# AdaLN block: sliding-window attention, then a top-two mixture of experts

A Trainium2 kernel in Tile, and a series of changes to it. Each change is traced through the code, then its result is given.

With D = 256, HD = 1024, FF = 1024 and E = 8, 131 steps `u` work through 16 groups of 256 tokens and 8 head pairs, interleaving projection, scores, softmax, values and output projection over TensorE, VectorE, ScalarE and GPSIMD; many operands are split into high and low fp32r parts. One `close` generator per group stores the residual to `of`, picks two experts per token and scatters the token's row into `xbuf`; `advance` steps these generators. In `xbuf`, rows 4096 to 5119 hold slots 0 to 127 of every expert, rows 2048 to 4095 hold slots 128 to 383, and rows 0 to 2047 hold slots 384 to 639. Items then load such rows, run the two expert layers and scatter-add into `of`. Tracked dependencies order the engines and DMAs in code order, and a tagged slot is given again only after every accessor of its earlier tile is done.

## The inputs

The reference program's inputs, by name, type and shape:

~~~text
L0_attn_x: float32 [2, 2048, 256]
L0_attn_Wqkv: float32 [256, 3072]
L0_attn_Wout: float32 [1024, 256]
L0_ffn_gate_w: float32 [8, 256]
L0_ffn_gate_b: float32 [8]
L0_ffn_W1: float32 [8, 256, 1024]
L0_ffn_b1: float32 [8, 1024]
L0_ffn_W2: float32 [8, 1024, 256]
L0_ffn_b2: float32 [8, 256]
L0_c: float32 [2, 256]
L0_wmod: float32 [256, 1536]
~~~

## The kernel

This version passes the check below.

~~~python
from contextlib import ExitStack
import concourse.bass as bass
import concourse.tile as tile
from concourse import mybir
from concourse._compat import with_exitstack
from concourse.masks import make_identity
FP = mybir.dt.float32
FR = mybir.dt.float32r
I32 = mybir.dt.int32
AF = mybir.ActivationFunctionType
ALU = mybir.AluOpType
AX = mybir.AxisListType
PSUM = bass.MemoryType.PSUM
DRAM = bass.MemoryType.DRAM
P = 128
EPS = 1e-5
MASKED = -1e30
LOG_TINY = -87.33654
BIG = 3.0e38
@with_exitstack
def adaln_block_kernel(
    ctx: ExitStack,
    tc: tile.TileContext,
    x: bass.AP,
    wqkv: bass.AP,
    wout: bass.AP,
    gate_w: bass.AP,
    gate_b: bass.AP,
    w1: bass.AP,
    b1: bass.AP,
    w2: bass.AP,
    b2: bass.AP,
    c: bass.AP,
    wmod: bass.AP,
    out: bass.AP,
):
    nc = tc.nc
    B, S, D = x.shape
    DH = 64
    H = wqkv.shape[1] // 3 // DH
    HD = H * DH
    E, _, FF = w1.shape
    CAP = 640
    KC = 2
    NSLOT = E * CAP
    T = B * S
    NT = T // P
    ND = D // P
    NP = H // 2
    NF = FF // P
    NB = CAP // P
    SBT = 2
    NG = NT // SBT
    GPB = S // P // SBT
    TS = SBT * P
    LOW = 1 + SBT
    assert NB == LOW + SBT
    QSCALE = DH ** -0.5
    ROW = D + 8
    TOK = D
    WGT = D + 2
    xf = x.rearrange("b s d -> (b s) d")
    of = out.rearrange("b s d -> (b s) d")
    dram = ctx.enter_context(tc.tile_pool(name="dram", bufs=1, space=DRAM))
    xbuf = [dram.tile([NSLOT, ROW], FP, name=f"xbuf{k}", tag=f"xbuf{k}") for k in range(KC)]
    const = ctx.enter_context(tc.tile_pool(name="const", bufs=1))
    bigw = ctx.enter_context(tc.tile_pool(name="bigw", bufs=1))
    stage = ctx.enter_context(tc.tile_pool(name="stage", bufs=2))
    ps = ctx.enter_context(tc.tile_pool(name="ps", bufs=2, space=PSUM))
    def bank(name):
        return ps.tile([P, 512], FP, tag="bank", name=name)
    ident = const.tile([P, P], FP, name="ident")
    rows = const.tile([P, B, 4, D], FP, name="rows")
    rowd = dram.tile([B, 4, D], FP, name="rowd", tag="rowd")
    b1T = const.tile([P, E * NF], FP, name="b1T")
    tri = const.tile([P, P], FP, name="tri")
    ones = const.tile([P, P], FP, name="ones")
    gwT = const.tile([P, ND, E], FP, name="gwT")
    gbias = const.tile([P, E], FP, name="gbias")
    rev = const.tile([P, E], FP, name="rev")
    pref = const.tile([P, NT + 1, KC, E], FP, name="pref")
    tokid = const.tile([P, NT], I32, name="tokid")
    eps = const.tile([P, SBT], FP, name="eps")
    mhalf = const.tile([P, SBT], FP, name="mhalf")
    xp = ctx.enter_context(tc.tile_pool(name="xp", bufs=3))
    cl = ctx.enter_context(tc.tile_pool(name="close", bufs=2))
    small = ctx.enter_context(tc.tile_pool(name="small", bufs=3))
    def split(hi, lo, raw, scale=None, eng=nc.vector):
        if scale is None:
            nc.scalar.copy(hi, raw)
            eng.tensor_tensor(lo, raw, hi, ALU.subtract)
        else:
            nc.scalar.mul(hi, raw, scale)
            nc.vector.scalar_tensor_tensor(lo, raw, scale, hi, ALU.mult, ALU.subtract)
    def load_split(hi, lo, src, shape, name, scale=None, pool=stage, eng=nc.vector):
        raw = pool.tile(shape, FP, tag="raw", name=f"raw_{name}", bufs=2)
        nc.sync.dma_start(out=raw, in_=src)
        split(hi, lo, raw, scale, eng)
    def load_expert(e, pool, tag):
        w = pool.tile([P, 2, ND * FF + NF * D], FR, tag=tag, name=f"we_{e}", bufs=1)
        wa = w[:, :, 0 : ND * FF].rearrange("p a (k f) -> p a k f", k=ND)
        wb = w[:, :, ND * FF :].rearrange("p a (k d) -> p a k d", k=NF)
        def pieces():
            for i in range(2):
                s = slice(i * FF // 2, (i + 1) * FF // 2)
                load_split(
                    wa[:, 0, :, s], wa[:, 1, :, s], w1[e, :, s].rearrange("(k p) f -> p k f", p=P),
                    [P, ND, FF // 2], f"w1_{e}_{i}",
                )
                yield
            for i in range(2):
                s = slice(i * NF // 2, (i + 1) * NF // 2)
                load_split(
                    wb[:, 0, s, :], wb[:, 1, s, :],
                    w2[e, i * FF // 2 : (i + 1) * FF // 2, :].rearrange("(k p) d -> p k d", p=P),
                    [P, NF // 2, D], f"w2_{e}_{i}",
                )
                yield
        return wa, wb, pieces()
    attn = ExitStack()
    aw = attn.enter_context(tc.tile_pool(name="attn_w", bufs=1))
    wq = bigw.tile([P, 2, ND, 3 * HD], FR, tag="big", name="wq")
    wo = aw.tile([P, 2, NP, D], FR, name="wo")
    mask = aw.tile([P, 2, 2 * P], FP, name="mask")
    kr = aw.tile([P, 2, NP, 2 * SBT, P], FR, name="kr")
    cols = aw.tile([P, 2, ND, B], FP, name="cols")
    def load_x(g):
        xg = xp.tile([P, SBT, D], FP, tag="x", name=f"x_{g}")
        nc.sync.dma_start(
            out=xg, in_=xf[g * TS : (g + 1) * TS, :].rearrange("(t p) d -> p t d", p=P)
        )
        return xg
    wk = attn.enter_context(tc.tile_pool(name="work", bufs=2, reuse_waits="tile"))
    psa = attn.enter_context(tc.tile_pool(name="psa", bufs=1, space=PSUM, reuse_waits="tile"))
    def norm_stats(src, name):
        mv = small.tile([P, SBT, 2], FP, tag="mv", name=f"mv_{name}")
        for t in range(SBT):
            st = small.tile([P, 6], FP, tag="st", name=f"st_{name}_{t}")
            nc.vector.bn_stats(st, src[:, t, :])
            nc.vector.bn_aggr(mv[:, t, :], st)
        ve = small.tile([P, SBT], FP, tag="ve", name=f"ve_{name}")
        nc.gpsimd.tensor_tensor(ve, mv[:, :, 1], eps, ALU.add)
        rs = small.tile([P, SBT], FP, tag="rs", name=f"rs_{name}")
        nc.gpsimd.tensor_tensor(rs, ve, mhalf, ALU.pow)
        return mv, rs
    def passes(out_, pairs, start=True, stop=True, **kw):
        last = len(pairs) - 1
        for n, ((ah, al), (bh, bl)) in enumerate(pairs):
            for i, (a, b) in enumerate(((ah, bh), (ah, bl), (al, bh))):
                nc.tensor.matmul(
                    out=out_, lhsT=a, rhs=b,
                    start=start and n == 0 and i == 0,
                    stop=stop and n == last and i == 2, **kw,
                )
    qs, vs, xs = {}, {}, {}
    def project(g):
        b = g // GPB
        xg = xs[g]
        mv, rs = norm_stats(xg, f"a{g}")
        yield
        z = wk.tile([P, SBT, D], FP, tag="t2", name=f"z_{g}")
        for t in range(SBT):
            nc.vector.tensor_scalar(
                z[:, t, :], xg[:, t, :], mv[:, t, 0:1], rs[:, t : t + 1],
                ALU.subtract, ALU.mult,
            )
        yield
        tp = bank(f"tp_h{g}")
        for k in range(ND):
            for t in range(SBT):
                nc.tensor.transpose(
                    tp[:, k * TS + t * P : k * TS + (t + 1) * P], z[:, t, k * P : (k + 1) * P], ident
                )
        hT = wk.tile([P, ND, TS], FP, tag="t2", name=f"hT_{g}")
        for k in range(ND):
            nc.vector.tensor_scalar(
                hT[:, k, :], tp[:, k * TS : (k + 1) * TS],
                cols[:, 1, k, b : b + 1], cols[:, 0, k, b : b + 1], ALU.mult, ALU.add,
            )
        hh = wk.tile([P, ND, TS], FR, tag="hh", name=f"hh_{g}", bufs=1)
        hl = wk.tile([P, ND, TS], FR, tag="hl", name=f"hl_{g}", bufs=1)
        split(hh, hl, hT)
        yield
        slot = (g % 2) * SBT
        for p2 in range(NP // 2):
            for i in range(2):
                pq = bank(f"pq_{g}_{p2}_{i}")
                for j in range(2):
                    f = slice(i * HD + (2 * p2 + j) * P, i * HD + (2 * p2 + j + 1) * P)
                    passes(
                        pq[:, j * TS : (j + 1) * TS],
                        [
                            ((wq[:, 0, k, f], wq[:, 1, k, f]), (hh[:, k, :], hl[:, k, :]))
                            for k in range(ND)
                        ],
                    )
                if i == 0:
                    qh = wk.tile([P, 2, TS], FR, tag="qh", name=f"qh_{g}_{p2}")
                    ql = wk.tile([P, 2, TS], FR, tag="ql", name=f"ql_{g}_{p2}")
                    qs[g, p2] = (qh, ql)
                    src, dh, dl = pq.rearrange("p (j t) -> p j t", j=2), qh, ql
                else:
                    src = pq.rearrange("p (j t n) -> p j t n", j=2, t=SBT)
                    dh, dl = (
                        kr[:, n, 2 * p2 : 2 * p2 + 2, slot : slot + SBT, :] for n in range(2)
                    )
                nc.scalar.copy(dh, src)
                nc.vector.tensor_tensor(dl, src, dh, ALU.subtract)
            yield
            t, hf = p2 % SBT, p2 // SBT
            pv = bank(f"pv_{g}_{t}_{hf}")
            f = slice(2 * HD + hf * 512, 2 * HD + (hf + 1) * 512)
            passes(
                pv,
                [
                    (
                        (hh[:, k, t * P : (t + 1) * P], hl[:, k, t * P : (t + 1) * P]),
                        (wq[:, 0, k, f], wq[:, 1, k, f]),
                    )
                    for k in range(ND)
                ],
            )
            v = wl.tile([P, 512], FP, tag=f"v{t}{hf}", name=f"v_{g}_{t}_{hf}", bufs=1 + t)
            nc.scalar.copy(v, pv)
            vs[g, t, hf] = v
            yield
    first = project(0)
    with tc.tile_pool(name="setup", bufs=1) as sp:
        cr = sp.tile([B * ND, P], FP, name="cr")
        nc.sync.dma_start(out=cr, in_=c.rearrange("b (k p) -> (b k) p", p=P))
        xs[0] = load_x(0)
        wm = sp.tile([P, ND, 6 * D], FP, name="wm")
        wmv = wmod.rearrange("(k p) f -> p k f", p=P)
        nc.sync.dma_start(out=wm[:, :, 0 : 2 * D], in_=wmv[:, :, 0 : 2 * D])
        gw = sp.tile([E, D], FP, name="gw")
        nc.scalar.dma_start(out=gw, in_=gate_w)
        b1r = sp.tile([E * NF, P], FP, name="b1r")
        nc.scalar.dma_start(out=b1r, in_=b1.rearrange("e (k p) -> (e k) p", p=P))
        nc.scalar.dma_start(
            out=gbias, in_=gate_b.rearrange("(a e) -> a e", a=1).to_broadcast([P, E])
        )
        make_identity(nc, ident)
        nc.gpsimd.memset(ones, 1.0)
        nc.gpsimd.affine_select(
            out=tri, in_=ones, pattern=[[1, P]], compare_op=ALU.is_gt, fill=0.0,
            base=0, channel_multiplier=-1,
        )
        zero = sp.tile([P, P], FP, name="zero")
        nc.gpsimd.memset(zero, 0.0)
        for i in range(2):
            nc.gpsimd.affine_select(
                out=mask[:, i, i * P : (i + 1) * P], in_=zero, pattern=[[1, P]],
                compare_op=ALU.is_gt, fill=MASKED, base=0, channel_multiplier=-1,
            )
            nc.gpsimd.affine_select(
                out=mask[:, i, (1 - i) * P : (2 - i) * P], in_=zero, pattern=[[-1, P]],
                compare_op=ALU.is_ge, fill=MASKED, base=0, channel_multiplier=1,
            )
        irev = sp.tile([P, E], I32, name="irev")
        nc.gpsimd.iota(irev, pattern=[[-P, E]], base=E * P, channel_multiplier=0)
        nc.vector.tensor_copy(rev, irev)
        nc.gpsimd.iota(tokid, pattern=[[P, NT]], base=0, channel_multiplier=1)
        nc.vector.memset(pref[:, 0, :, :], 0.0)
        nc.vector.memset(eps, EPS)
        nc.vector.memset(mhalf, -0.5)
        next(first)
        sg = sp.tile([B * ND, P], FP, name="sg")
        nc.scalar.activation(sg, cr, AF.Exp, scale=-1.0)
        nc.vector.tensor_scalar(sg, sg, 1.0, None, ALU.add)
        nc.vector.reciprocal(sg, sg)
        nc.vector.tensor_tensor(sg, sg, cr, ALU.mult)
        tp = bank("tp_c")
        nc.tensor.transpose(tp[:, 0 : B * ND], sg, ident[0 : B * ND, 0 : B * ND])
        scT = sp.tile([P, B, ND], FP, name="scT")
        nc.vector.tensor_copy(scT.rearrange("p b k -> p (b k)"), tp[:, 0 : B * ND])
        mc = bank("mod_cols")
        for m in range(2):
            for d in range(ND):
                o = (m * ND + d) * B
                for k in range(ND):
                    nc.tensor.matmul(
                        out=mc[:, o : o + B],
                        lhsT=wm[:, k, m * D + d * P : m * D + (d + 1) * P],
                        rhs=scT[:, :, k],
                        start=(k == 0),
                        stop=(k == ND - 1),
                    )
        colf = cols.rearrange("p m d b -> p (m d b)")
        nc.vector.tensor_copy(colf[:, 0 : ND * B], mc[:, 0 : ND * B])
        nc.vector.tensor_scalar(
            colf[:, ND * B : 2 * ND * B], mc[:, ND * B : 2 * ND * B], 1.0, None, ALU.add
        )
        next(first)
        next(first)
        for i in range(2):
            for j in range(3):
                f = slice(j * HD + i * HD // 2, j * HD + (i + 1) * HD // 2)
                load_split(
                    wq[:, 0, :, f], wq[:, 1, :, f], wqkv[:, f].rearrange("(k p) f -> p k f", p=P),
                    [P, ND, HD // 2], f"wq{i}_{j}", QSCALE if j == 0 else None,
                    pool=sp if (3 * i + j) % 2 else stage,
                    eng=nc.gpsimd if j == 1 or (i, j) == (0, 2) else nc.vector,
                )
        nc.sync.dma_start(out=wm[:, :, 2 * D :], in_=wmv[:, :, 2 * D :])
        for i in range(2):
            s = slice(i * NP // 2, (i + 1) * NP // 2)
            load_split(
                wo[:, 0, s, :], wo[:, 1, s, :],
                wout[i * HD // 2 : (i + 1) * HD // 2, :].rearrange("(k p) d -> p k d", p=P),
                [P, NP // 2, D], f"wo{i}", pool=stage if i else sp,
                eng=nc.gpsimd if i else nc.vector,
            )
        next(first)
        tp = bank("tp_g")
        for k in range(ND):
            nc.tensor.transpose(
                tp[:, k * E : (k + 1) * E], gw[:, k * P : (k + 1) * P], ident[0:E, 0:E]
            )
        nc.vector.tensor_copy(gwT.rearrange("p k e -> p (k e)"), tp[:, 0 : ND * E])
        tp = bank("tp_b1")
        nc.tensor.transpose(tp[:, 0 : E * NF], b1r, ident[0 : E * NF, 0 : E * NF])
        nc.vector.tensor_copy(b1T, tp[:, 0 : E * NF])
        wide4 = sp.tile([B, 4, D], FP, name="wide4")
        sgn = sp.tile([B, D], FP, name="sgn")
        mag = sp.tile([B, D], FP, name="mag")
        for g in range(2):
            mr = bank(f"mod_rows{g}")
            for k in range(ND):
                nc.tensor.matmul(
                    out=mr[0:B, :],
                    lhsT=scT[:, :, k],
                    rhs=wm[:, k, (2 + 2 * g) * D : (4 + 2 * g) * D],
                    start=(k == 0),
                    stop=(k == ND - 1),
                )
            gate, plain = (mr[0:B, 0:D], mr[0:B, D:]) if g == 0 else (mr[0:B, D:], mr[0:B, 0:D])
            nc.vector.tensor_scalar(sgn, gate, 0.0, 2.0, ALU.is_ge, ALU.mult)
            nc.vector.tensor_scalar(sgn, sgn, -1.0, None, ALU.add)
            nc.vector.tensor_tensor(mag, gate, sgn, ALU.mult)
            nc.vector.scalar_tensor_tensor(
                wide4[:, 3 * g, :], mag, 0.25, sgn, ALU.max, ALU.mult
            )
            if g == 0:
                nc.vector.tensor_copy(wide4[:, 1, :], plain)
            else:
                nc.vector.tensor_scalar(wide4[:, 2, :], plain, 1.0, None, ALU.add)
        nc.sync.dma_start(out=rowd, in_=wide4)
        nc.sync.dma_start(
            out=rows.rearrange("p b i d -> p (b i d)"),
            in_=rowd.rearrange("(a b) i d -> a (b i d)", a=1).to_broadcast([P, B * 4 * D]),
        )
        xs[1] = load_x(1)
        blank = stage.tile([P, ROW], FP, tag="raw", name="blank")
        nc.gpsimd.memset(blank, 0.0)
        nc.gpsimd.memset(blank[:, TOK : TOK + 1].bitcast(I32), 2 * T)
    def clear(i):
        for k in range(KC):
            tc.keep_in_program_order(
                nc.scalar.dma_start(
                    out=xbuf[k][i * CAP : (i + 1) * CAP, :].rearrange("(p n) d -> p n d", p=P),
                    in_=blank.rearrange("p (a d) -> p a d", a=1).to_broadcast([P, NB, ROW]),
                )
            )
    wl = attn.enter_context(tc.tile_pool(name="work_late", bufs=2, reuse_waits="tile"))
    early = attn.enter_context(tc.tile_pool(name="early", bufs=1, reuse_waits="tile"))
    def key_blocks(g, t):
        own = (g % 2) * SBT + t
        before = (own - 1) % (2 * SBT)
        if before < own:
            return slice(before, own + 1), 0
        return slice(own, before + 1, before - own), 1
    pms, dens, pTs, avs = {}, {}, {}, {}
    def scores(g, hp):
        first = g % GPB == 0
        nm = f"{g}_{hp}"
        qh, ql = (a[:, hp % 2, :] for a in qs[g, hp // 2])
        sc = [psa.tile([P, SBT, 2 * P], FP, tag="sc", name=f"sc_{nm}_{h}", bufs=2) for h in range(2)]
        for t in range(SBT):
            blk, bef = key_blocks(g, t)
            lo = P if first and t == 0 else 0
            if lo:
                blk, bef = slice(blk.start, blk.start + 1) if bef else slice(blk.stop - 1, blk.stop), 0
            for i in range(3):
                for h in range(2):
                    r = slice(h * DH, (h + 1) * DH)
                    q = (qh, qh, ql)[i]
                    nc.tensor.matmul(
                        out=sc[h][:, t, lo:],
                        lhsT=q[r, t * P : (t + 1) * P],
                        rhs=kr[r, (0, 1, 0)[i], hp, blk, :],
                        start=(i == 0), stop=(i == 2),
                    )
        pm = wk.tile([P, 2, SBT, 2 * P], FP, tag="pm", name=f"pm_{nm}", bufs=3)
        mx = small.tile([P, 2, SBT], FP, tag="mx", name=f"mx_{nm}")
        den = small.tile([P, 2, SBT], FP, tag="den", name=f"den_{nm}", bufs=4)
        for h in range(2):
            for t in range(SBT):
                lo = P if first and t == 0 else 0
                _, bef = key_blocks(g, t)
                nc.vector.tensor_tensor_reduce(
                    pm[:, h, t, lo:], sc[h][:, t, lo:], mask[:, 0 if lo else bef, lo:], -1.0, BIG,
                    ALU.add, ALU.min, mx[:, h, t : t + 1],
                )
        yield
        for h in range(2):
            for t in range(SBT):
                lo = P if first and t == 0 else 0
                nc.scalar.activation(
                    pm[:, h, t, lo:], pm[:, h, t, lo:], AF.Exp, bias=mx[:, h, t : t + 1],
                    scale=-1.0, accum_out=den[:, h, t : t + 1],
                )
        pms[g, hp], dens[g, hp] = pm, den
    def normalize(g, hp):
        pm, den = pms[g, hp], dens.pop((g, hp))
        nm = f"{g}_{hp}"
        rd = small.tile([P, 2, SBT], FP, tag="rd", name=f"rd_{nm}")
        nc.vector.reciprocal(rd, den)
        if g % GPB == 0:
            for h in range(2):
                nc.gpsimd.tensor_tensor(
                    pm[:, h, 0, P:], pm[:, h, 0, P:],
                    rd[:, h, 0:1].to_broadcast([P, P]), ALU.mult,
                )
                nc.gpsimd.tensor_tensor(
                    pm[:, h, 1, :], pm[:, h, 1, :],
                    rd[:, h, 1:2].to_broadcast([P, 2 * P]), ALU.mult,
                )
        else:
            pmv = pm.rearrange("p h t k -> p (h t) k")
            nc.gpsimd.tensor_tensor(
                pmv, pmv,
                rd.rearrange("p h (t a) -> p (h t) a", a=1).to_broadcast([P, 2 * SBT, 2 * P]),
                ALU.mult,
            )
    def turn(g, hp):
        pm = pms.pop((g, hp))
        first = g % GPB == 0
        nm = f"{g}_{hp}"
        _, bef = key_blocks(g, 0)
        own = 1 if first else 1 - bef
        pT = wl.tile([P, 2, 2 * TS], FP, tag="pT", name=f"pT_{nm}")
        lo = P if first else 0
        for h in range(2):
            tp = psa.tile([P, 2 * TS], FP, tag="tp", name=f"tp_{nm}_{h}", bufs=2)
            for o, (t, kb) in enumerate(((0, 1 - own), (0, own), (1, 0), (1, 1))):
                if o == 0 and first:
                    continue
                nc.tensor.transpose(
                    tp[:, o * P : (o + 1) * P], pm[:, h, t, kb * P : (kb + 1) * P], ident
                )
            if h == 0:
                nc.scalar.copy(pT[:, h, lo:], tp[:, lo:])
            else:
                nc.vector.tensor_copy(pT[:, h, lo:], tp[:, lo:])
        pTs[g, hp] = pT
    def values(g, hp):
        pT = pTs.pop((g, hp))
        nm = f"{g}_{hp}"
        av = psa.tile([P, TS], FP, tag="av", name=f"av_{nm}")
        hf = hp // (NP // 2)
        f0 = (hp % (NP // 2)) * P
        parts = [(vs[g, 0, hf], P, 3 * P, 0), (vs[g, 1, hf], 3 * P, 4 * P, P)]
        if g % GPB:
            parts.append((vs[g - 1, 1, hf], 0, P, 0))
        for n, (v, lo, hi, q0) in enumerate(parts):
            for h in range(2):
                nc.tensor.matmul(
                    out=av[h * DH : (h + 1) * DH, q0 : q0 + hi - lo],
                    lhsT=v[:, f0 + h * DH : f0 + (h + 1) * DH],
                    rhs=pT[:, h, lo:hi],
                    start=(n == 0), stop=(n == len(parts) - 1), skip_group_check=True,
                )
        ah = wl.tile([P, TS], FR, tag="ah", name=f"ah_{nm}")
        al = wl.tile([P, TS], FR, tag="al", name=f"al_{nm}")
        nc.scalar.copy(ah, av)
        nc.vector.tensor_tensor(al, av, ah, ALU.subtract)
        avs[g, hp] = (ah, al)
    pos = {}
    def out_project(g, hp):
        ah, al = avs.pop((g, hp))
        if hp == 0:
            pos[g] = psa.tile([P, SBT, D], FP, tag="po", name=f"po_{g}")
        for t in range(SBT):
            s = slice(t * P, (t + 1) * P)
            passes(
                pos[g][:, t, :],
                [((ah[:, s], al[:, s]), (wo[:, 0, hp, :], wo[:, 1, hp, :]))],
                start=(hp == 0 and t == 0), stop=(hp == NP - 1), skip_group_check=True,
            )
    def close(g):
        b = g // GPB
        j0 = g * SBT
        late = g == NG - 1
        last = g >= NG - 2
        adder = nc.vector if last else nc.gpsimd
        po, xg = pos.pop(g), xs.pop(g)
        def wide2(a):
            return a.rearrange("p (t d) -> p t d", t=1).to_broadcast([P, SBT, D])
        h2 = cl.tile([P, SBT, ROW], FP, tag="h2", name=f"h2_{g}")
        hd = h2[:, :, 0:D]
        nc.vector.tensor_tensor(hd, po, wide2(rows[:, b, 0, :]), ALU.mult)
        nc.vector.tensor_tensor(xg, xg, hd, ALU.add)
        nc.sync.dma_start(
            out=of[g * TS : (g + 1) * TS, :].rearrange("(t p) d -> p t d", p=P), in_=xg
        )
        mv, rs = norm_stats(xg, f"f{g}")
        yield
        for t in range(SBT):
            nc.vector.tensor_scalar(
                h2[:, t, 0:D], xg[:, t, :], mv[:, t, 0:1], rs[:, t : t + 1],
                ALU.subtract, ALU.mult,
            )
        adder.tensor_tensor(hd, hd, wide2(rows[:, b, 2, :]), ALU.mult)
        adder.tensor_tensor(hd, hd, wide2(rows[:, b, 1, :]), ALU.add)
        nc.gpsimd.memset(h2[:, :, D:ROW], 0.0)
        nc.gpsimd.tensor_copy(
            h2[:, :, TOK : TOK + 1].bitcast(I32),
            tokid[:, j0 : j0 + SBT].rearrange("p (t a) -> p t a", a=1),
        )
        yield
        tp = bank(f"tp_f{g}")
        for t in range(SBT):
            for k in range(ND):
                o = t * ND + k
                nc.tensor.transpose(tp[:, o * P : (o + 1) * P], h2[:, t, k * P : (k + 1) * P], ident)
        h2T = cl.tile([P, SBT * ND, P], FP, tag="h2T", name=f"h2T_{g}", bufs=1)
        nc.scalar.copy(h2T.rearrange("p o t -> p (o t)"), tp)
        yield
        pl = bank(f"pl_{g}")
        for t in range(SBT):
            for k in range(ND):
                nc.tensor.matmul(
                    out=pl[:, t * E : (t + 1) * E], lhsT=h2T[:, t * ND + k, :], rhs=gwT[:, k, :],
                    start=(k == 0), stop=(k == ND - 1),
                )
        lg = small.tile([P, SBT, E], FP, tag="lg", name=f"lg_{g}")
        nc.vector.tensor_tensor(
            lg, pl[:, 0 : SBT * E].rearrange("p (t e) -> p t e", t=SBT),
            gbias.rearrange("p (a e) -> p a e", a=1).to_broadcast([P, SBT, E]), ALU.add,
        )
        def tile3(name):
            return small.tile([P, SBT, E], FP, tag=name, name=f"{name}_{g}", bufs=2)
        def tile2(name, n=SBT):
            return small.tile([P, n], FP, tag=name, name=f"{name}_{g}", bufs=2)
        def wide(a):
            return a.rearrange("p (t a) -> p t a", a=1).to_broadcast([P, SBT, E])
        revb = rev.rearrange("p (a e) -> p a e", a=1).to_broadcast([P, SBT, E])
        top = tile2("top")
        nc.vector.tensor_reduce(top, lg, AX.X, ALU.max)
        d = tile3("d")
        nc.vector.tensor_tensor(d, lg, wide(top), ALU.subtract)
        nc.vector.tensor_scalar(d, d, LOG_TINY, None, ALU.max)
        ex = tile3("ex")
        nc.scalar.activation(ex, d, AF.Exp)
        oh = small.tile([P, SBT, KC, E], FP, tag="oh", name=f"oh_{g}")
        pick = small.tile([P, SBT, KC], FP, tag="pick", name=f"pick_{g}")
        for k in range(KC):
            best = tile2("best")
            nc.vector.tensor_reduce(best, d, AX.X, ALU.max)
            cand = tile3("cand")
            nc.vector.tensor_tensor(cand, d, wide(best), ALU.is_equal)
            nc.vector.tensor_tensor(cand, cand, revb, ALU.mult)
            first = tile2("first")
            nc.vector.tensor_reduce(first, cand, AX.X, ALU.max)
            nc.vector.tensor_copy(pick[:, :, k], first)
            nc.vector.tensor_tensor(oh[:, :, k, :], revb, wide(first), ALU.is_equal)
            if k + 1 < KC:
                gone = tile3("gone")
                nc.vector.tensor_scalar(gone, oh[:, :, k, :], MASKED, None, ALU.mult)
                nc.vector.tensor_tensor(d, d, gone, ALU.add)
        for t in range(SBT):
            nc.vector.tensor_tensor(
                pref[:, j0 + t + 1, :, :], pref[:, j0 + t, :, :], oh[:, t, :, :], ALU.add
            )
        yield
        if not last:
            yield
        cnt = bank(f"cnt_{g}")
        n = SBT * KC * E
        ohf = oh.rearrange("p t k e -> p (t k e)")
        if not last:
            nc.tensor.matmul(out=cnt[:, 0:n], lhsT=tri, rhs=ohf, start=True, stop=False)
            nc.tensor.matmul(
                out=cnt[:, 0:n], lhsT=ones,
                rhs=pref[:, j0 : j0 + SBT, :, :].rearrange("p t k e -> p (t k e)"),
                start=False, stop=True,
            )
        else:
            kw = dict(skip_group_check=True)
            nc.tensor.matmul(out=cnt[:, 0:n], lhsT=tri, rhs=ohf, start=True, stop=False, **kw)
            for t in range(1, SBT):
                nc.tensor.matmul(
                    out=cnt[:, t * KC * E : n], lhsT=ones, rhs=ohf[:, 0 : n - t * KC * E],
                    start=False, stop=(t == SBT - 1), **kw,
                )
            for t in range(SBT):
                nc.tensor.matmul(
                    out=cnt[:, n + t * KC * E : n + (t + 1) * KC * E], lhsT=ones,
                    rhs=pref[:, j0, :, :].rearrange("p k e -> p (k e)"),
                    start=False, stop=True, **kw,
                )
        sm = tile2("sm")
        nc.vector.tensor_reduce(sm, ex, AX.X, ALU.add)
        rsm = tile2("rsm")
        nc.vector.reciprocal(rsm, sm)
        for k in range(KC):
            pe = tile3("pe")
            nc.vector.tensor_tensor(pe, oh[:, :, k, :], ex, ALU.mult)
            pv = tile2("pv")
            nc.vector.tensor_reduce(pv, pe, AX.X, ALU.add)
            nc.vector.tensor_tensor(h2[:, :, WGT + 2 * k + b], pv, rsm, ALU.mult)
        yield
        pk = pick.rearrange("p t k -> p (t k)")
        def own(lo, name):
            mine = small.tile([P, SBT * KC, E], FP, tag="mine", name=f"{name}_mine_{g}")
            nc.vector.tensor_tensor(
                mine.rearrange("p a e -> p (a e)"), cnt[:, lo : lo + n], ohf, ALU.mult
            )
            r = tile2(name, SBT * KC)
            nc.vector.tensor_reduce(r, mine, AX.X, ALU.add)
            return r
        pos_ = own(0, "pos")
        slot = tile2("slot", SBT * KC)
        over = tile2("over", SBT * KC)
        sslot = small.tile([P, SBT * KC], I32, tag="sslot", name=f"sslot_{g}")
        before = own(n, "bef") if last else None
        if last:
            nc.vector.tensor_tensor(over, pos_, before, ALU.add)
        nc.vector.tensor_scalar(
            over, over if last else pos_, float(CAP), float(2 * NSLOT), ALU.is_ge, ALU.mult
        )
        rows_of = NSLOT
        if late:
            nc.vector.scalar_tensor_tensor(slot, pk, -float(SBT), pos_, ALU.mult, ALU.subtract)
            nc.vector.tensor_scalar(slot, slot, float(E * TS + TS - 1), None, ALU.add)
            rows_of = E * TS
        else:
            if last:
                nc.vector.scalar_tensor_tensor(pos_, before, float(P), pos_, ALU.max, ALU.add)
                rows_of = 2 * E * TS
            in2 = tile2("in2", SBT * KC)
            nc.vector.tensor_scalar(in2, pos_, float(P), None, ALU.is_ge)
            in3 = tile2("in3", SBT * KC)
            nc.vector.tensor_scalar(
                in3, pos_, float(LOW * P), -float((E + 1) * TS), ALU.is_ge, ALU.mult
            )
            nc.vector.tensor_tensor(slot, pos_, pk, ALU.subtract)
            nc.vector.scalar_tensor_tensor(
                in2, pk, float(E * P + P), in2, ALU.add, ALU.mult
            )
            nc.vector.tensor_tensor(in3, in3, in2, ALU.subtract)
            nc.vector.scalar_tensor_tensor(
                slot, slot, float(2 * E * TS + E * P), in3, ALU.add, ALU.add
            )
        dest = [a[0:rows_of, :] for a in xbuf]
        nc.vector.tensor_tensor(sslot, slot, over, ALU.add)
        for t in range(SBT):
            for k in range(KC):
                nc.gpsimd.indirect_dma_start(
                    out=dest[k],
                    out_offset=bass.IndirectOffsetOnAxis(
                        ap=sslot[:, t * KC + k : t * KC + k + 1], axis=0
                    ),
                    in_=h2[:, t, :],
                    in_offset=None,
                    bounds_check=rows_of - 1,
                    oob_is_err=False,
                )
    later = []
    def advance(n):
        while later and n:
            if next(later[0], later) is later:
                later.pop(0)
            else:
                n -= 1
    LAG = 2
    parts = [range(0, 1), range(1, LOW), range(LOW, NB)]
    items = []
    for e in range(E):
        if e == 0:
            its = [[(k, n) for k in range(KC) for n in r] for r in parts]
        elif e == E - 1:
            its = [[(0, n) for n in range(NB)], [(1, n) for n in range(LOW)], [(1, n) for n in parts[2]]]
        else:
            its = [[(k, n) for n in range(NB)] for k in range(KC)]
        items += [(e, it) for it in its]
    NI = len(items)
    xts, xTs, hms, yps, b2s = {}, {}, {}, {}, {}
    def load_slots(q):
        e, tiles = items[q]
        if q == 0:
            xt = early.tile([P, len(tiles), ROW], FP, tag="xt", name=f"xt_{q}")
        else:
            xt = mp.tile([P, NB, ROW], FP, tag="xt", name=f"xt_{q}", bufs=3)
        i = 0
        while i < len(tiles):
            k, n = tiles[i]
            m = 1
            (part,) = [r for r in parts if n in r]
            while i + m < len(tiles) and tiles[i + m] == (k, n + m) and n + m in part:
                m += 1
            r0 = (2 * E * SBT + e, (E + e) * SBT + n - 1, e * SBT + n - LOW)[parts.index(part)] * P
            nc.sync.dma_start(
                out=xt[:, i : i + m, :],
                in_=xbuf[k][r0 : r0 + m * P, :].rearrange("(n p) d -> p n d", p=P),
            )
            i += m
        xts[q] = xt
    def turn_slots(q, n0):
        if n0 == 0:
            pool, w = (mp, CAP) if q else (early, len(items[q][1]) * P)
            xTs[q] = [pool.tile([P, ND, w], FR, tag=f"xT{i}", name=f"xT{i}_{q}") for i in range(2)]
        m = min(2, len(items[q][1]) - n0)
        if m <= 0:
            return
        tp = bank(f"tp_x{q}_{n0}")
        tpv = tp.rearrange("p (d s) -> p d s", d=ND)
        for n in range(m):
            for d in range(ND):
                nc.tensor.transpose(
                    tpv[:, d, n * P : (n + 1) * P], xts[q][:, n0 + n, d * P : (d + 1) * P], ident
                )
        s = slice(n0 * P, (n0 + m) * P)
        split(xTs[q][0][:, :, s], xTs[q][1][:, :, s], tpv[:, :, 0 : m * P])
    def first_layer(q, f):
        e, tiles = items[q]
        wa = experts[e][0]
        xh, xl = xTs[q]
        bias = b1T[:, e * NF + f : e * NF + f + 1]
        W = len(tiles) * P
        pool, w, bufs = (mp, CAP, 2) if q else (early, W, 1)
        per = w // W
        if f % per == 0:
            first_layer.at = [
                pool.tile([P, w], FR, tag=f"hm{i}", name=f"hm{i}_{q}_{f}", bufs=2 + bufs)
                for i in range(2)
            ]
        o = (f % per) * W
        hh, hl = (a[:, o : o + W] for a in first_layer.at)
        r = pool.tile([P, w], FP, tag="r", name=f"r_{q}_{f}", bufs=bufs)
        nw = (W + 511) // 512
        for i in range(nw):
            s = slice(i * W // nw, (i + 1) * W // nw)
            if q:
                ph = pm_.tile([P, 512], FP, tag="ph", name=f"ph_{q}_{f}_{i}", bufs=3)
            else:
                ph = psa.tile([P, 512], FP, tag="sc", name=f"ph_{q}_{f}_{i}", bufs=2)
            phv = ph[:, 0 : W // nw]
            passes(
                phv,
                [
                    (
                        (wa[:, 0, d, f * P : (f + 1) * P], wa[:, 1, d, f * P : (f + 1) * P]),
                        (xh[:, d, s], xl[:, d, s]),
                    )
                    for d in range(ND)
                ],
            )
            nc.scalar.activation(hh[:, s], phv, AF.Relu, bias=bias)
            nc.vector.tensor_scalar(r[:, s], phv, bias, 0.0, ALU.add, ALU.max)
        nc.gpsimd.tensor_tensor(hl, r[:, 0:W], hh, ALU.subtract)
        hms[q, f] = (hh, hl)
    def second_layer(q, f, only=None):
        e, tiles = items[q]
        wb = experts[e][1]
        hh, hl = hms[q, f]
        two = 1 if q == NI - 1 else 2
        if q not in yps:
            if q:
                yps[q] = [
                    pm_.tile([P, 2, D], FP, tag=f"y{i}", name=f"y{i}_{q}")
                    for i in range((len(tiles) + two - 1) // two)
                ]
            else:
                yps[q] = [bank("y0").rearrange("p (n d) -> p n d", n=2)]
        for n in range(len(tiles)):
            if only is not None and n != only:
                continue
            s = slice(n * P, (n + 1) * P)
            passes(
                yps[q][n // two][:, n % two, :],
                [((hh[:, s], hl[:, s]), (wb[:, 0, f, :], wb[:, 1, f, :]))],
                start=(f == 0 and n % two == 0), stop=(f == NF - 1), skip_group_check=True,
            )
    def scale_of(q, n):
        k = items[q][1][n][0]
        gw_ = (mp if q else early).tile([P, D], FP, tag="gw", name=f"gw_{q}_{n}")
        wt = xts[q][:, n, WGT + 2 * k : WGT + 2 * k + 2]
        nc.scalar.mul(gw_, rows[:, 0, 3, :], wt[:, 0:1])
        nc.vector.scalar_tensor_tensor(gw_, rows[:, 1, 3, :], wt[:, 1:2], gw_, ALU.mult, ALU.add)
        return gw_
    ready = []
    def results(q, n0, m):
        e = items[q][0]
        two = 1 if q == NI - 1 else 2
        if q:
            ys = mp.tile([P, 2, D], FP, tag="ys", name=f"ys_{q}_{n0}", bufs=4)
        else:
            ys = early.tile([P, 2, D], FP, tag="ys", name=f"ys_{q}_{n0}")
        nc.vector.tensor_tensor(
            ys[:, 0:m, :], yps[q][n0 // two][:, 0:m, :],
            b2s[e].rearrange("p (a d) -> p a d", a=1).to_broadcast([P, m, D]), ALU.add,
        )
        ready.extend((q, n0 + i, ys[:, i, :]) for i in range(m))
    def give(count, scales=None):
        for q, n, y in ready[:count]:
            gw_ = scales[n] if scales else scale_of(q, n)
            nc.vector.tensor_tensor(y, y, gw_, ALU.mult)
            nc.gpsimd.indirect_dma_start(
                out=of,
                out_offset=bass.IndirectOffsetOnAxis(
                    ap=xts[q][:, n, TOK : TOK + 1].bitcast(I32), axis=0
                ),
                in_=y,
                in_offset=None,
                bounds_check=T - 1,
                oob_is_err=False,
                compute_op=ALU.add,
            )
        del ready[:count]
    NU = NG * NP
    STEPS = {-1: 1, 0: 2, 1: 3, 2: 3}
    def first_item():
        turn_slots(0, 0)
        yield
        for f in range(NF + LAG):
            if f < NF:
                first_layer(0, f)
            if f >= LAG:
                second_layer(0, f - LAG)
            yield
        results(0, 0, 2)
    start = first_item()
    plan = {}
    for g in range(NG):
        gen = project(g) if g else first
        n0 = g * NP
        at = [n0 - 6, n0 - 5, n0 - 3, n0 - 2] if g else []
        for n in at + [max(n0 - 1, 0), n0, *range(n0 + 1, n0 + 6)]:
            plan.setdefault(n, []).append(gen)
    for u in range(NU + 3):
        g, hp = divmod(u, NP)
        if u % NP == NP - 2 and g + 2 < NG:
            xs[g + 2] = load_x(g + 2)
        if 0 <= u - 2 < NU:
            turn(*divmod(u - 2, NP))
        unit = scores(g, hp) if u < NU else iter(())
        next(unit, None)
        if 0 <= u - 4 < E:
            clear(u - 4)
        if 0 <= u - 1 < NU:
            normalize(*divmod(u - 1, NP))
        next(unit, None)
        for gen in plan.get(u, ()):
            next(gen, None)
        if 0 <= u - 3 < NU:
            out_project(*divmod(u - 3, NP))
        advance(1)
        if 0 <= u - 2 < NU:
            values(*divmod(u - 2, NP))
        if u >= 3 and (u - 3) % NP == NP - 1:
            later.append(close((u - 3) // NP))
        if u >= NU - 6:
            advance(1)
        if u == NU - NP + 5:
            experts = {0: load_expert(0, bigw, "big")}
            for _ in experts[0][2]:
                pass
        if u == NU - NP + 3:
            b2s[0] = const.tile([P, D], FP, name="b2_0")
            nc.sync.dma_start(out=b2s[0], in_=b2[0:1, :].to_broadcast([P, D]))
            load_slots(0)
        for _ in range(STEPS.get(u - NU, 0)):
            next(start, None)
    for _ in start:
        advance(1)
    give(2)
    attn.close()
    mp = ctx.enter_context(tc.tile_pool(name="moe", bufs=2, reuse_waits="tile"))
    pm_ = ctx.enter_context(tc.tile_pool(name="pmoe", bufs=1, space=PSUM, reuse_waits="tile"))
    load_slots(1)
    for n0 in range(0, NB, 2):
        turn_slots(1, n0)
    for v in range(NF, NI * NF + LAG):
        q, f = divmod(v, NF)
        q2, f2 = divmod(v - LAG, NF)
        m2 = len(items[q2][1])
        ends = f2 == NF - 1 and q2 < NI - 1
        if q2 and ends:
            second_layer(q2, f2)
            for n0 in range(0, m2, 2):
                results(q2, n0, min(2, m2 - n0))
        if f2 == NF - 1 and q2 and q2 + 2 < NI:
            load_slots(q2 + 2)
        if q < NI:
            e = items[q][0]
            if e not in b2s:
                b2s[e] = mp.tile([P, D], FP, tag="b2", name=f"b2_{e}")
                nc.scalar.dma_start(out=b2s[e], in_=b2[e : e + 1, :].to_broadcast([P, D]))
            if e + 1 < E and f in (3, 5):
                if e + 1 not in experts:
                    experts[e + 1] = load_expert(
                        e + 1, *((bigw, "big") if e % 2 else (mp, "odd"))
                    )
                next(experts[e + 1][2], None)
            first_layer(q, f)
            if q == 1:
                advance(1 if f < 3 else -1)
                if f == 3:
                    load_slots(2)
            f0 = 5 if q == 1 else 4
            if f0 <= f < f0 + 3 and q + 1 < NI:
                turn_slots(q + 1, 2 * (f - f0))
        if 0 < q2 < NI - 1 and not ends:
            second_layer(q2, f2)
        give(1)
    q = NI - 1
    scales = [scale_of(q, n) for n in range(len(items[q][1]))]
    for n in range(len(items[q][1])):
        for f in range(NF):
            second_layer(q, f, n)
        results(q, n, 1)
        give(1, scales)
_INS = [
    "L0_attn_x", "L0_attn_Wqkv", "L0_attn_Wout", "L0_ffn_gate_w", "L0_ffn_gate_b", "L0_ffn_W1",
    "L0_ffn_b1", "L0_ffn_W2", "L0_ffn_b2", "L0_c", "L0_wmod",
]
def kernel(**inputs):
    import numpy as _np
    import concourse.bacc as _bacc
    from concourse.bass_utils import run_bass_kernel_spmd as _run
    nc = _bacc.Bacc("TRN2", target_bir_lowering=False, num_devices=1)
    arrays, args = {}, []
    for name in _INS:
        a = _np.ascontiguousarray(inputs[name])
        arrays[f"in_{name}_dram"] = a
        args.append(
            nc.dram_tensor(f"in_{name}_dram", a.shape, mybir.dt.from_np(a.dtype), kind="ExternalInput").ap()
        )
    shape = arrays["in_L0_attn_x_dram"].shape
    args.append(nc.dram_tensor("out_0_dram", shape, FP, kind="ExternalOutput").ap())
    with tile.TileContext(nc, schedule_with_timeline_sim=True) as tc:
        adaln_block_kernel(tc, *args)
    r = _run(nc, [arrays], core_ids=[0])
    return r.results[0]["out_0_dram"]
~~~

## The check

Each version is built for the chip and then run in the instruction-level simulator with its race detector on. The run must end, and the outputs must be finite and agree with the reference within bounds. A version can fail by a data race (a PSUM bank conflict among them), a semaphore race, a deadlock, NaN or inf, wrong values, a read of memory that it has not written, or a refusal by the build. The simulator fills memory that was never written with NaN and refuses most reads of bytes that still belong to an earlier tile. Tile gives a tile its slot at its first write; tiles of one tag take their slots in the order in which the code first writes them, while other ready work may be reordered; a deadlock over slots is found when the kernel is built.

## Change 1, to the kernel above

~~~diff
--- before.py
+++ after.py
@@ -82,7 +82,7 @@
     tokid = const.tile([P, NT], I32, name="tokid")
     eps = const.tile([P, SBT], FP, name="eps")
     mhalf = const.tile([P, SBT], FP, name="mhalf")
-    xp = ctx.enter_context(tc.tile_pool(name="xp", bufs=3))
+    xp = ctx.enter_context(tc.tile_pool(name="xp", bufs=4))
     cl = ctx.enter_context(tc.tile_pool(name="close", bufs=2))
     small = ctx.enter_context(tc.tile_pool(name="small", bufs=3))
     def split(hi, lo, raw, scale=None, eng=nc.vector):
@@ -177,8 +177,8 @@
                 hT[:, k, :], tp[:, k * TS : (k + 1) * TS],
                 cols[:, 1, k, b : b + 1], cols[:, 0, k, b : b + 1], ALU.mult, ALU.add,
             )
-        hh = wk.tile([P, ND, TS], FR, tag="hh", name=f"hh_{g}", bufs=1)
-        hl = wk.tile([P, ND, TS], FR, tag="hl", name=f"hl_{g}", bufs=1)
+        hh = wk.tile([P, ND, TS], FR, tag="hh", name=f"hh_{g}")
+        hl = wk.tile([P, ND, TS], FR, tag="hl", name=f"hl_{g}")
         split(hh, hl, hT)
         yield
         slot = (g % 2) * SBT
~~~

The change gives pool `xp` a fourth buffer and lets the tags `hh` and `hl` in `wk` use the pool's two buffers instead of one. Two things are to be checked: whether all SBUF pools that are open together up to `early` fit in a partition, and whether each reuse of an `x`, `hh` or `hl` slot waits for the last reader of its earlier tile.

An `x` tile, `[P, SBT, D]` in fp32, takes 2 KiB per partition, and so does each `hh` or `hl` tile. The pools opened before `early` and still open then hold, in KiB: `const` 13.1, `bigw` 48 (`wq`), `stage` 8, `xp` 4 x 2 = 8, `close` 6.1, `small` 3.2, `attn_w` 50 (`wo` 16, `mask` 2, `kr` 32), `work` 32 and `work_late` 24. That makes 192.5.

`early` adds `xt` 2.06, the two `xT` tags 4, three slots each of `hm0` and `hm1` 6, `r` 1, `gw` 1 and `ys` 2, so 16.06. The total is 208.5 KiB. The Trainium skill's SBUF page leaves 224 - 16 = 208 KiB per partition, so `early` cannot be placed.

The slots would have been safe. `x_4`, loaded at `u` = 22, follows `x_0`, last read by `close(0)` at `u` = 12. `hh_2`, written at `u` = 13, follows `hh_0`, last read at `u` = 5. Each reuse waits for those accessors, but the build stops at the space.

Verdict: the build refuses it.

Result: the version was refused by the build.

~~~text
ValueError: Not enough space for pool "early" with 16.0625 kb per partition, max_allocated=0 in MemoryType.SB. There was 15.375 kb per partition left
  Pool allocated at kernel.py:365
  line 943, in kernel: adaln_block_kernel(tc, *args)
~~~

## Change 2, to the kernel above

~~~diff
--- before.py
+++ after.py
@@ -890,7 +890,7 @@
             second_layer(q2, f2)
             for n0 in range(0, m2, 2):
                 results(q2, n0, min(2, m2 - n0))
-        if f2 == NF - 1 and q2 and q2 + 2 < NI:
+        if f2 == NF - 1 and q2 + 2 < NI:
             load_slots(q2 + 2)
         if q < NI:
             e = items[q][0]
@@ -905,12 +905,9 @@
                 next(experts[e + 1][2], None)
             first_layer(q, f)
             if q == 1:
-                advance(1 if f < 3 else -1)
-                if f == 3:
-                    load_slots(2)
-            f0 = 5 if q == 1 else 4
-            if f0 <= f < f0 + 3 and q + 1 < NI:
-                turn_slots(q + 1, 2 * (f - f0))
+                advance(1)
+            if f in (4, 5, 6) and q + 1 < NI:
+                turn_slots(q + 1, 2 * (f - 4))
         if 0 < q2 < NI - 1 and not ends:
             second_layer(q2, f2)
         give(1)
~~~

The change moves `load_slots(2)` into the general `load_slots(q2 + 2)` branch, advances the `later` generators one step per `f` in item 1, and starts `turn_slots(2, ...)` at `f` equal to 4. Two things are to be checked: whether every `close` scatter into the `xbuf` rows of item 2 is issued before `load_slots(2)` reads them, and whether `advance(1)` exhausts `later` before item 1 ends.

For item 2 (expert 0, `n` = 3 and 4) `load_slots` reads rows 0 to 255 of both `xbuf` tensors. `close(15)` is `late`: its `dest` covers rows 0 to `E * TS` - 1 = 2047, so its tokens for expert 0 land in those rows. Being `last`, it has five yields, and its scatter runs in the sixth `next`. Appended at `u` = 130, it reaches yield 1 there. `STEPS` has taken 9 of the 11 yields of `start`, so `for _ in start` makes two trips: yields 2 and 3. Item 1 at `f` = 0 (`v` = 8) gives yield 4.

At `v` = 9, `q2` is 0 and `f2` is 7, so `load_slots(2)` is issued there, before that trip's `advance(1)`. The scatter follows only at `v` = 10. Later in the code, it waits for the read; the read does not wait for it. The rows that `close(15)` fills still hold `blank`, whose token `2 * T` is dropped by `bounds_check=T - 1`.

`later` is empty after `f` = 2, within item 1, but after the read. Tokens of the last group routed to expert 0 lose that expert's output.

Verdict: it gives wrong values.

Result: the version gave wrong values.

~~~text
output 0 (2, 2048, 256): relative error 3.843e-02 (under 2e-2 is asked for); farthest at (1, 1810, 126): 0.6803974509239197 for -3.299034357070923
~~~

## Change 3, to the kernel above

~~~diff
--- before.py
+++ after.py
@@ -85,17 +85,18 @@
     xp = ctx.enter_context(tc.tile_pool(name="xp", bufs=3))
     cl = ctx.enter_context(tc.tile_pool(name="close", bufs=2))
     small = ctx.enter_context(tc.tile_pool(name="small", bufs=3))
-    def split(hi, lo, raw, scale=None, eng=nc.vector):
+    def split(hi, lo, raw, scale=None, eng=nc.vector, keep=False):
         if scale is None:
-            nc.scalar.copy(hi, raw)
-            eng.tensor_tensor(lo, raw, hi, ALU.subtract)
+            parts = [nc.scalar.copy(hi, raw), eng.tensor_tensor(lo, raw, hi, ALU.subtract)]
+            for p in parts if keep else ():
+                tc.keep_in_program_order(p)
         else:
             nc.scalar.mul(hi, raw, scale)
             nc.vector.scalar_tensor_tensor(lo, raw, scale, hi, ALU.mult, ALU.subtract)
-    def load_split(hi, lo, src, shape, name, scale=None, pool=stage, eng=nc.vector):
+    def load_split(hi, lo, src, shape, name, scale=None, pool=stage, eng=nc.vector, keep=False):
         raw = pool.tile(shape, FP, tag="raw", name=f"raw_{name}", bufs=2)
         nc.sync.dma_start(out=raw, in_=src)
-        split(hi, lo, raw, scale, eng)
+        split(hi, lo, raw, scale, eng, keep)
     def load_expert(e, pool, tag):
         w = pool.tile([P, 2, ND * FF + NF * D], FR, tag=tag, name=f"we_{e}", bufs=1)
         wa = w[:, :, 0 : ND * FF].rearrange("p a (k f) -> p a k f", k=ND)
@@ -105,7 +106,7 @@
                 s = slice(i * FF // 2, (i + 1) * FF // 2)
                 load_split(
                     wa[:, 0, :, s], wa[:, 1, :, s], w1[e, :, s].rearrange("(k p) f -> p k f", p=P),
-                    [P, ND, FF // 2], f"w1_{e}_{i}",
+                    [P, ND, FF // 2], f"w1_{e}_{i}", keep=e > 0,
                 )
                 yield
             for i in range(2):
@@ -113,7 +114,7 @@
                 load_split(
                     wb[:, 0, s, :], wb[:, 1, s, :],
                     w2[e, i * FF // 2 : (i + 1) * FF // 2, :].rearrange("(k p) d -> p k d", p=P),
-                    [P, NF // 2, D], f"w2_{e}_{i}",
+                    [P, NF // 2, D], f"w2_{e}_{i}", keep=e > 0,
                 )
                 yield
         return wa, wb, pieces()
@@ -686,10 +687,14 @@
         items += [(e, it) for it in its]
     NI = len(items)
     xts, xTs, hms, yps, b2s = {}, {}, {}, {}, {}
+    def load_b2(e):
+        pool = mp if e else const
+        b2s[e] = pool.tile([P, D], FP, tag="b2", name=f"b2_{e}")
+        nc.sync.dma_start(out=b2s[e], in_=b2[e : e + 1, :].to_broadcast([P, D]))
     def load_slots(q):
         e, tiles = items[q]
-        if q == 0:
-            xt = early.tile([P, len(tiles), ROW], FP, tag="xt", name=f"xt_{q}")
+        if q < 2:
+            xt = (cl if q else early).tile([P, len(tiles), ROW], FP, tag="xt", name=f"xt_{q}", bufs=1)
         else:
             xt = mp.tile([P, NB, ROW], FP, tag="xt", name=f"xt_{q}", bufs=3)
         i = 0
@@ -786,9 +791,11 @@
         k = items[q][1][n][0]
         gw_ = (mp if q else early).tile([P, D], FP, tag="gw", name=f"gw_{q}_{n}")
         wt = xts[q][:, n, WGT + 2 * k : WGT + 2 * k + 2]
-        nc.scalar.mul(gw_, rows[:, 0, 3, :], wt[:, 0:1])
+        tc.keep_in_program_order(nc.scalar.mul(gw_, rows[:, 0, 3, :], wt[:, 0:1]))
         nc.vector.scalar_tensor_tensor(gw_, rows[:, 1, 3, :], wt[:, 1:2], gw_, ALU.mult, ALU.add)
         return gw_
+    after = mybir.DependencyInfo(mybir.DependencyClass.Sync, mybir.DependencyReason.DATA)
+    given = {}
     ready = []
     def results(q, n0, m):
         e = items[q][0]
@@ -806,7 +813,7 @@
         for q, n, y in ready[:count]:
             gw_ = scales[n] if scales else scale_of(q, n)
             nc.vector.tensor_tensor(y, y, gw_, ALU.mult)
-            nc.gpsimd.indirect_dma_start(
+            add = nc.gpsimd.indirect_dma_start(
                 out=of,
                 out_offset=bass.IndirectOffsetOnAxis(
                     ap=xts[q][:, n, TOK : TOK + 1].bitcast(I32), axis=0
@@ -817,6 +824,13 @@
                 oob_is_err=False,
                 compute_op=ALU.add,
             )
+            ins = add.ins
+            if q:
+                for other in given.get(q, ()):
+                    tc.declare_no_dep(ins, other, reason="different rows")
+                for other in given[q - 1]:
+                    tc.add_manual_dep(ins, other.name, after, reason="rows of the item before")
+            given.setdefault(q, []).append(ins)
         del ready[:count]
     NU = NG * NP
     STEPS = {-1: 1, 0: 2, 1: 3, 2: 3}
@@ -867,9 +881,10 @@
             for _ in experts[0][2]:
                 pass
         if u == NU - NP + 3:
-            b2s[0] = const.tile([P, D], FP, name="b2_0")
-            nc.sync.dma_start(out=b2s[0], in_=b2[0:1, :].to_broadcast([P, D]))
+            load_b2(0)
             load_slots(0)
+        if u == NU + 2:
+            load_slots(1)
         for _ in range(STEPS.get(u - NU, 0)):
             next(start, None)
     for _ in start:
@@ -878,7 +893,8 @@
     attn.close()
     mp = ctx.enter_context(tc.tile_pool(name="moe", bufs=2, reuse_waits="tile"))
     pm_ = ctx.enter_context(tc.tile_pool(name="pmoe", bufs=1, space=PSUM, reuse_waits="tile"))
-    load_slots(1)
+    experts[1] = load_expert(1, mp, "odd")
+    load_b2(1)
     for n0 in range(0, NB, 2):
         turn_slots(1, n0)
     for v in range(NF, NI * NF + LAG):
@@ -895,9 +911,8 @@
         if q < NI:
             e = items[q][0]
             if e not in b2s:
-                b2s[e] = mp.tile([P, D], FP, tag="b2", name=f"b2_{e}")
-                nc.scalar.dma_start(out=b2s[e], in_=b2[e : e + 1, :].to_broadcast([P, D]))
-            if e + 1 < E and f in (3, 5):
+                load_b2(e)
+            if e + 1 < E and (f in (3, 5) if e else q == 2 and f in (0, 2, 4, 6)):
                 if e + 1 not in experts:
                     experts[e + 1] = load_expert(
                         e + 1, *((bigw, "big") if e % 2 else (mp, "odd"))
~~~

The change loads item 1 and `b2` of expert 1 earlier, moves expert 1's weight pieces into item 2, pins some scalar and split instructions in program order, and replaces dependencies among the accumulating scatters to `of` with declared ones. Two things are to be checked: whether scatters exempted by `declare_no_dep` touch distinct rows while different items stay ordered, and whether every `close` scatter that `load_slots(1)` must see is issued before it.

All tiles of an item belong to one expert. In `close` the second pick follows `gone`, which adds -1e30 at the first pick, so a token has at most one row per expert; blank rows carry `2 * T`, beyond `bounds_check=T - 1`. The pairs given to `declare_no_dep` therefore add to distinct rows of `of`. Different experts share tokens, and the Trainium skill's DMA page warns that a write landing inside an accumulate's read and write is lost. `ready` is first in, first out, so `given[q - 1]` is complete at item q's first scatter, and each scatter takes a `Sync` edge on all of it. Item 0 keeps its tracked waits on the `of` stores.

`load_slots(1)`, at `u` = 130, reads rows 2048 to 2303. `close(14)`, appended at `u` = 122 with five yields, reaches 1 there, 3 at 123, 5 at 124 and scatters at 125; `close(13)` scattered at 121. `close(15)` writes only rows below 2048.

`xt_1` adds 4.1 KiB to `close`, a pool that outlives `attn.close()`; with `early` the sum is 206.7 of 208 KiB. Every wait of a pinned instruction, for data or for a slot, points to earlier code, so pinning closes no circle.

Verdict: it passes the check.

Result: the version passed the check.

## Change 4, to the kernel above

~~~diff
--- before.py
+++ after.py
@@ -82,7 +82,7 @@
     tokid = const.tile([P, NT], I32, name="tokid")
     eps = const.tile([P, SBT], FP, name="eps")
     mhalf = const.tile([P, SBT], FP, name="mhalf")
-    xp = ctx.enter_context(tc.tile_pool(name="xp", bufs=3))
+    xp = ctx.enter_context(tc.tile_pool(name="xp", bufs=4))
     cl = ctx.enter_context(tc.tile_pool(name="close", bufs=2))
     small = ctx.enter_context(tc.tile_pool(name="small", bufs=3))
     def split(hi, lo, raw, scale=None, eng=nc.vector):
~~~

The change raises the buffer count of pool `xp`, which holds the `x` tiles that `load_x` fills, from three to four. Two things are to be checked: whether a `load_x` that reuses an `x` slot waits for the `close` that last reads the earlier tile, and whether `xp` together with every SBUF pool open beside it, `early` included, fits in a partition.

`load_x(g + 2)` runs at `u` = 8g + 6, and with four buffers it takes the slot of group g - 2. That tile is read by `project(g - 2)` and, last, by `close(g - 2)`, which is appended at `u` = 8g - 6. Its step at 8g - 5 issues the residual add, the store to `of` and the statistics; its step at 8g - 4 issues the final read, the `tensor_scalar` into `h2`. All these stand at least ten trips before the load. A slot is given again only when every accessor has completed, the store included, so the load waits for them, and none of them waits for the load. The first case is `x_4` at `u` = 22 over `x_0`, last read at `u` = 12.

An `x` tile is 2 x 256 x 4 B = 2 KiB, so `xp` grows from 6 to 8. In KiB: `const` 13.1, `bigw` 48, `stage` 8, `xp` 8, `close` 6.1, `small` 3.2, `attn_w` 50, `work` 28, `work_late` 24: 188.5. `early` needs 16.06, which makes 204.5 of 208. After `attn.close()`, `moe` needs 104.5 beside 86.4, which also fits.

Verdict: it passes the check.

Result: the version passed the check.

## Change 5, on top of change 3

~~~diff
--- before.py
+++ after.py
@@ -196,8 +196,8 @@
                         ],
                     )
                 if i == 0:
-                    qh = wk.tile([P, 2, TS], FR, tag="qh", name=f"qh_{g}_{p2}")
-                    ql = wk.tile([P, 2, TS], FR, tag="ql", name=f"ql_{g}_{p2}")
+                    qh = wk.tile([P, 2, TS], FR, tag="qh", name=f"qh_{g}_{p2}", bufs=4)
+                    ql = wk.tile([P, 2, TS], FR, tag="ql", name=f"ql_{g}_{p2}", bufs=4)
                     qs[g, p2] = (qh, ql)
                     src, dh, dl = pq.rearrange("p (j t) -> p j t", j=2), qh, ql
                 else:
@@ -221,7 +221,7 @@
                     for k in range(ND)
                 ],
             )
-            v = wl.tile([P, 512], FP, tag=f"v{t}{hf}", name=f"v_{g}_{t}_{hf}", bufs=1 + t)
+            v = wl.tile([P, 512], FP, tag=f"v{t}{hf}", name=f"v_{g}_{t}_{hf}", bufs=2 + t)
             nc.scalar.copy(v, pv)
             vs[g, t, hf] = v
             yield
~~~

The change gives the tags `qh` and `ql` four buffers each and adds one buffer to every `v` tag in `wl`. Two things are to be checked: whether `wk`, `wl`, `early` and the other SBUF pools open with them fit in a partition, and whether `scores` and `values` finish reading each `qh`, `ql` and `v` tile before its slot is written again.

A `qh` or `ql` tile, `[P, 2, TS]` in fp32r, takes 2 KiB. Two more slots for each tag add 8 KiB, so `work` goes from 28 to 36. A `v` tile, `[P, 512]`, also takes 2 KiB; the four tags `v00`, `v01`, `v10` and `v11` gain one slot each, so `work_late` goes from 24 to 32. The version it starts from already holds the 4.1 KiB `xt_1` in `close`.

In KiB: `const` 13.1, `bigw` 48, `stage` 8, `xp` 6, `close` 10.25, `small` 3.2, `attn_w` 50, `work` 36, `work_late` 32. That is 206.6 of the 208 in a partition, under 1.5 left. `early` needs 16.06 (`xt` 2.06, `xT` 4, `hm` 6, `r` 1, `gw` 1, `ys` 2), so it cannot be placed.

The readers would be done in time. `qh` of (g, p2), written at `u` = 8g - 2 + 2 p2, follows (g - 1, p2), last read by `scores` at 8g - 7 + 2 p2. A `v0` tile written at 8g - 1 + 4 hf follows one last read by `values` at 8g - 11 + 4 hf. The kernel fails to build on space alone.

Verdict: the build refuses it.

Result: the version was refused by the build.

~~~text
ValueError: Not enough space for pool "early" with 16.0625 kb per partition, max_allocated=0 in MemoryType.SB. There was 1.25 kb per partition left
  Pool allocated at kernel.py:366
  line 958, in kernel: adaln_block_kernel(tc, *args)
~~~

## Change 6, on top of change 3

~~~diff
--- before.py
+++ after.py
@@ -114,7 +114,7 @@
                 load_split(
                     wb[:, 0, s, :], wb[:, 1, s, :],
                     w2[e, i * FF // 2 : (i + 1) * FF // 2, :].rearrange("(k p) d -> p k d", p=P),
-                    [P, NF // 2, D], f"w2_{e}_{i}", keep=e > 0,
+                    [P, NF // 2, D], f"w2_{e}_{i}",
                 )
                 yield
         return wa, wb, pieces()
@@ -178,8 +178,8 @@
                 hT[:, k, :], tp[:, k * TS : (k + 1) * TS],
                 cols[:, 1, k, b : b + 1], cols[:, 0, k, b : b + 1], ALU.mult, ALU.add,
             )
-        hh = wk.tile([P, ND, TS], FR, tag="hh", name=f"hh_{g}", bufs=1)
-        hl = wk.tile([P, ND, TS], FR, tag="hl", name=f"hl_{g}", bufs=1)
+        hh = wk.tile([P, ND, TS], FR, tag="hh", name=f"hh_{g}")
+        hl = wk.tile([P, ND, TS], FR, tag="hl", name=f"hl_{g}")
         split(hh, hl, hT)
         yield
         slot = (g % 2) * SBT
~~~

The change stops pinning the expert `w2` splits in program order and lets the tags `hh` and `hl` use the two buffers of `wk`. Two things are to be checked: whether the `w2` splits, free to be reordered, still release the `raw` slots without a circular wait, and whether the SBUF pools open together, including the `xt` tile in `cl`, fit in a partition.

Each expert passes four pieces through the two `raw` slots of `stage`: two of `w1`, then two of `w2`. A `w2` piece takes the slot of a `w1` piece, whose readers are its copy and subtract, pinned for `e > 0`. Those wait for their own DMA and for the expert tile's slot. For `e` from 1, expert `e + 1` first writes at `f` = 3 of expert e's first item, while expert `e - 1` is last read by `second_layer` at `f` = 1 there; expert 1 takes a fresh `odd` slot. Every wait points to earlier code, so unpinned `w2` splits close no circle.

An `hh` or `hl` tile is `[P, ND, TS]`, 2 x 256 x 4 B = 2 KiB. A second slot for both lifts `work` from 28 to 32 KiB. In the version it starts from, `close` also holds `xt_1`, 4 x 264 x 4 B = 4.1 KiB. In KiB: `const` 13.1, `bigw` 48, `stage` 8, `xp` 6, `close` 10.25, `small` 3.2, `attn_w` 50, `work` 32, `work_late` 24: 194.6. With 16.06 for `early` the sum is 210.7, above the 208 of a partition, so `early` finds no room.

Verdict: the build refuses it.

Result: the version was refused by the build.

~~~text
ValueError: Not enough space for pool "early" with 16.0625 kb per partition, max_allocated=0 in MemoryType.SB. There was 13.25 kb per partition left
  Pool allocated at kernel.py:366
  line 958, in kernel: adaln_block_kernel(tc, *args)
~~~

## Change 7, to the kernel above

~~~diff
--- before.py
+++ after.py
@@ -177,8 +177,8 @@
                 hT[:, k, :], tp[:, k * TS : (k + 1) * TS],
                 cols[:, 1, k, b : b + 1], cols[:, 0, k, b : b + 1], ALU.mult, ALU.add,
             )
-        hh = wk.tile([P, ND, TS], FR, tag="hh", name=f"hh_{g}", bufs=1)
-        hl = wk.tile([P, ND, TS], FR, tag="hl", name=f"hl_{g}", bufs=1)
+        hh = wk.tile([P, ND, TS], FR, tag="hh", name=f"hh_{g}")
+        hl = wk.tile([P, ND, TS], FR, tag="hl", name=f"hl_{g}")
         split(hh, hl, hT)
         yield
         slot = (g % 2) * SBT
~~~

The change drops `bufs=1` from the tags `hh` and `hl`, so that each uses the two buffers of pool `wk`. Two things are to be checked: whether the projection matmuls of a group finish reading its `hh` and `hl` before `project` reuses those slots, and whether the larger `wk` fits in a partition with `wl`, `early` and the other open SBUF pools.

`split(hh, hl, hT)` stands in the third step of `project(g)`, which `plan` puts at `u` = 8g - 3 (group 0 does it in the setup). After it the readers are the `pq` and `pv` matmuls; the last, `pv` for `p2` = 3, is the eleventh step, at `u` = 8g + 5. With two slots, `hh_g` and `hl_g` follow group g - 2, whose last `pv` is issued at `u` = 8g - 11, eight trips earlier. The first reuse is `hh_2` at `u` = 13 over `hh_0`, last read at `u` = 5. A slot is given again only after all accessors of its tile have completed, so ScalarE's copy into `hh` and VectorE's subtract into `hl` wait for those matmuls, which wait for nothing later.

Each tile is 2 x 256 x 4 B = 2 KiB, so `work` goes from 28 to 32 KiB. In KiB: `const` 13.1, `bigw` 48, `stage` 8, `xp` 6, `close` 6.1, `small` 3.2, `attn_w` 50, `work` 32, `work_late` 24: 190.5. `early` adds 16.06, which makes 206.5, and the Trainium skill's SBUF page leaves 208.

Verdict: it passes the check.

Result: the version passed the check.
